# A change to a kernel

A Trainium2 kernel in Tile for eight cores. Each change is traced through the code before it is run; then its result is given, and at the end why.

## The inputs

From the reference program:

~~~python
kernel_name = 'mk_metaformer_d1_conv_nchw384_r4_bbacc4'
~~~

The reference program's inputs, by name, type and shape, before any split over the cores:

~~~text
x: bfloat16 [4, 96, 56, 56]
L0_conv_xl: bfloat16 [1]
L0_conv_qkv_w: bfloat16 [288, 96]
L0_conv_proj_w: bfloat16 [96, 96]
L0_conv_proj_b: bfloat16 [96]
L0_ffn_gate_w: bfloat16 [96, 4]
L0_ffn_gate_b: bfloat16 [4]
L0_ffn_w1: bfloat16 [4, 96, 384]
L0_ffn_b1: bfloat16 [4, 384]
L0_ffn_w2: bfloat16 [4, 384, 96]
L0_ffn_b2: bfloat16 [4, 96]
~~~

## The kernel

This version passes the check below.

~~~python
import numpy as np
import ml_dtypes
import concourse.bass as bass
import concourse.tile as tile
from concourse import mybir
from concourse.libnrt import PhysicalAddress, ArmIdentity
from concourse.replica_groups import get_dma_mask_from_physical
F32 = mybir.dt.float32
BF16 = mybir.dt.bfloat16
ALU = mybir.AluOpType
ACT = mybir.ActivationFunctionType
AX = mybir.AxisListType
C = 96
NT = 14
P = 112
NW = 49
WARM = (6, 3, 14, 0, 10, 8, 0, 3, 3, 2)
def input_shard_spec():
    return {"x": (("core_a", "core_b"), None, "hbm", None)}
def _consts():
    cols = {}
    parts = []
    off = 0
    def add(name, a):
        nonlocal off
        full = np.zeros((128, a.shape[1]), np.float32)
        full[: a.shape[0]] = a
        cols[name] = (off, off + a.shape[1], a.shape[0])
        off += a.shape[1]
        parts.append(full)
    add("c96", 96.0 * np.eye(96) - 1.0)
    add("ident", np.eye(128))
    add("ones", np.ones((128, 1)))
    p = np.arange(P)
    j = (p % 56) // 8
    k = np.arange(27) % 9
    ok = (k[None, :] >= j[:, None]) & (k[None, :] <= j[:, None] + 2)
    add("p7", (j[:, None] == np.arange(7)[None, :]) / 64.0)
    cols["early"] = (0, off, 128)
    hd = np.arange(96) // 12
    add("hm", (hd[:, None] == np.arange(8)[None, :]).astype(np.float32))
    add("dg", (np.arange(52)[:, None] // 4 == np.arange(13)[None, :]).astype(np.float32))
    add("mask", np.tile(np.where(ok, 0.0, -1e30), (1, 14)))
    g = np.zeros((6, 9))
    g[1:6, 1:8] = 1
    add("ing", g.reshape(1, 54))
    return np.concatenate(parts, 1).astype(ml_dtypes.bfloat16), cols
def kernel(tc, ins, outs):
    nc = tc.nc
    out = outs[0]
    arr, cols = _consts()
    NCC = arr.shape[1]
    ctab = nc.inline_tensor(arr, name="consttab")
    x_d = ins["x"][0].rearrange("c h w -> c (h w)")
    by_logical = {ArmIdentity(q, n=128).logical: ArmIdentity(q, n=128).pa for q in range(128)}
    with tc.sbuf_pool(name="sb", bufs=1) as sb, tc.psum_pool(name="ps", bufs=1) as ps, (
        tc.manual_schedule(
            engines={
                mybir.EngineType.PE, mybir.EngineType.Activation, mybir.EngineType.DVE
            }
        )
    ):
        nc.scalar.preload_act_table_set("natural_log_exp_and_others")
        def bank(b, name, shape, dt=F32):
            return ps.tile(shape, dt, name=name, offset=2048 * b)
        wz = sb.tile([128, 512], BF16, name="wz")
        nc.vector.memset(wz[:], 0.0)
        def warm(n, cols=512, b=7):
            w = bank(b, "warm", [128, 512])
            for _ in range(n):
                nc.tensor.matmul(
                    w[:, 0:cols], wz[:, 0:128], wz[:, 0:cols], start=True, stop=True
                )
        warm(7)
        XN = sb.tile([C, 1568], BF16, name="XN")
        cst = sb.tile([128, NCC], BF16, name="cst")
        ne = cols["early"][1]
        nc.sync.dma_start(out=XN[:, 0:784], in_=x_d[:, 0:784])
        nc.scalar.dma_start(out=XN[:, 784:], in_=x_d[:, 784:])
        nc.sync.dma_start(out=cst[:, :ne], in_=ctab[:, 0:ne])
        nc.scalar.dma_start(out=cst[:, ne:], in_=ctab[:, ne:])
        def cc(name, rows=None):
            a, b, r = cols[name]
            return cst[: (rows or r), a:b]
        qkvw = sb.tile([C, 3, C], BF16, name="qkvw")
        qv = ins["L0_conv_qkv_w"].rearrange("(h s d) c -> s h d c", s=3, d=12)
        pw = sb.tile([C, C], BF16, name="pw")
        gwt = sb.tile([C, 4], BF16, name="gwt")
        pbt = sb.tile([C, 1], BF16, name="pbt")
        gbt = sb.tile([128, 4], BF16, name="gbt")
        nc.sync.dma_start(out=gwt[:], in_=ins["L0_ffn_gate_w"][:, :])
        for s in range(3):
            nc.sync.dma_start(out=qkvw[:, s, :], in_=qv[s])
        nc.sync.dma_start(out=pw[:], in_=ins["L0_conv_proj_w"][:, :])
        nc.sync.dma_start(out=pbt[:], in_=ins["L0_conv_proj_b"].rearrange("(c o) -> c o", o=1))
        nc.sync.dma_start(
            out=gbt[:],
            in_=ins["L0_ffn_gate_b"].rearrange("(o e) -> o e", o=1).broadcast_to([128, 4]),
        )
        W1 = sb.tile([C + 1, 4, 384], BF16, name="W1")
        nc.sync.dma_start(out=W1[0:C], in_=ins["L0_ffn_w1"].rearrange("e d h -> d e h"))
        nc.sync.dma_start(
            out=W1[C : C + 1], in_=ins["L0_ffn_b1"].rearrange("(o e) h -> o e h", o=1)
        )
        W2 = sb.tile([128, 4, 3, C], BF16, name="W2")
        for e in range(4):
            nc.sync.dma_start(
                out=W2[:, e], in_=ins["L0_ffn_w2"][e].rearrange("(k p) d -> p k d", p=128)
            )
        B2 = sb.tile([52, C], BF16, name="B2")
        nc.sync.dma_start(
            out=B2[:], in_=ins["L0_ffn_b2"][:, :].unsqueeze(0).broadcast_to([13, 4, C])
        )
        pid_sp = nc.sync.partition_id()
        pid_dve = nc.vector.partition_id()
        half = pid_dve % 2
        other = (pid_dve + 1) % 2
        def const(name, v):
            t = sb.tile([128, 1], F32, name=name)
            nc.vector.memset(t[:], v)
            return t
        eps1 = const("eps1", 1e-6)
        eps2 = const("eps2", 1e-5)
        sfp = sb.tile([C, 6, 9], BF16, name="sfp")
        nc.vector.memset(sfp[:], 0.0)
        XO = sb.tile([C, 1664], BF16, name="XO")
        AT = sb.tile([54, 1664], BF16, name="AT")
        sq2 = sb.tile([C, 1664], BF16, name="sq2")
        TT = sb.tile([C + 1, 1568], BF16, name="TT")
        for t in (XO, AT, sq2):
            nc.gpsimd.memset(t[:, 1568:], 0.0)
        Sown = sb.tile([C, 7, 2, 7], F32, name="Sown")
        nc.gpsimd.memset(Sown[:], 0.0)
        Srec = sb.tile([C, 7, 2, 7], F32, name="Srec")
        nc.gpsimd.memset(Srec[:, 0:2], 0.0)
        igt = sb.tile([C, 105], BF16, name="igt")
        nc.gpsimd.memset(igt[:, 104:105], 1.0)
        qm = sb.tile([C, 9, 36], BF16, name="qm")
        nc.gpsimd.memset(qm[:], 0.0)
        aT = sb.tile([NW, 8, 6, 9], BF16, name="aT")
        nc.gpsimd.memset(aT[:], 0.0)
        Ad = sb.tile([P, 4 * 225], BF16, name="Ad")
        nc.gpsimd.memset(Ad[:], 0.0)
        nc.gpsimd.tensor_copy(igt[:, 0:96], cc("ident")[:C, :C])
        nc.gpsimd.memset(TT[C : C + 1, :], 1.0)
        Wvm = sb.tile([C, 8, C], BF16, name="Wvm")
        nc.gpsimd.tensor_tensor(
            Wvm[:],
            qkvw[:, 2, :].unsqueeze(1).broadcast_to([C, 8, C]),
            cc("hm").unsqueeze(2).broadcast_to([C, 8, C]),
            ALU.mult,
        )
        def swap(recv, pairs):
            with tc.collective(
                replica_groups=[list(range(8))], shared_outs=[recv], sems=1,
                alternate_barrier_sems=True,
            ) as col:
                (sem,) = col.sems
                for arm in tc.SwitchCoreId([mybir.EngineType.Pool], n=128):
                    rank = arm.logical % 8
                    peer = by_logical[arm.logical - rank + (rank ^ 1)]
                    for to, of in pairs:
                        col.remote_dma(
                            to, of, remote_sem=sem, pid=peer.pnc, routing_id=peer.rid,
                            dma_engine_mask=get_dma_mask_from_physical(
                                arm.pa.phys, peer.phys
                            ),
                        )
                    n = bin(get_dma_mask_from_physical(peer.phys, arm.pa.phys)).count("1")
                    col.wait_inc(sem, n * len(pairs), acquire=[recv])
        GR = ((0, 448), (448, 896), (896, 1344), (1344, 1568))
        offs = (half * 1120, half * 224 + 448, other * 672 + 224, other * 1344)
        for (a, b), off in zip(GR, offs):
            nc.vector.tensor_copy(XO[:, a:b], XN[:, bass.ds(off, b - a)])
        xcs = sb.tile([P, NT, 97], BF16, name="xcs")
        rs = sb.tile([P, NT], F32, name="rs")
        lnv = sb.tile([P, NT], F32, name="lnv")
        prs = sb.tile([P, NT, 7], BF16, name="prs")
        pss = bank(5, "pss", [P, NT])
        psf = bank(6, "psf", [C, 28])
        def tiles(q):
            return range(4 * q, min(4 * q + 4, NT))
        def ssum(q, sq):
            for t, i in enumerate(tiles(q)):
                nc.tensor.matmul(
                    pss[:, i : i + 1], sq[:, t * P : (t + 1) * P], cc("ones")[:C, :],
                    start=True, stop=True,
                )
        sqs = []
        for q, (a, b) in enumerate(GR):
            n = (b - a) // P
            pxc = bank(q % 3, "pxc", [C, 512])[:, 0 : b - a]
            pxt = bank(3 + q % 2, "pxt", [P, 512])[:, 0 : 96 * n].rearrange(
                "p (t c) -> p t c", c=96
            )
            nc.tensor.matmul(pxc, cc("c96", C), XO[:, a:b], start=True, stop=True)
            for t, i in enumerate(tiles(q)):
                nc.tensor.matmul(
                    pxt[:, t, :], XO[:, i * P : (i + 1) * P], cc("c96", C),
                    start=True, stop=True,
                )
            sq = sb.tile([C, 448], BF16, name="sq", tag="sq", bufs=4)
            nc.scalar.activation(sq[:, : b - a], pxc, ACT.Square, scale=1.0 / 96.0)
            nc.vector.tensor_scalar(
                xcs[:, 4 * q : 4 * q + n, 0:96], pxt, 1.0 / 96.0, None, ALU.mult
            )
            if q:
                ssum(q - 1, sqs[-1])
            sqs.append(sq)
        pgc = bank(1, "pgc", [C, 4])
        nc.tensor.matmul(pgc[:], cc("c96", C), gwt[:], start=True, stop=True)
        psw = bank(2, "psw", [C, 2, C])
        for s in range(2):
            nc.tensor.matmul(
                psw[:, s, :], qkvw[:, s, :], cc("ident")[:C, :C], start=True, stop=True
            )
        ssum(3, sqs[3])
        nc.scalar.activation(lnv[:], pss[:], ACT.Ln, bias=eps1[:P], scale=1.0 / 96.0)
        nc.scalar.activation(rs[:], lnv[:], ACT.Exp, scale=-0.5)
        nc.scalar.activation(xcs[:, :, 96:97], lnv[:].unsqueeze(2), ACT.Exp, scale=0.5)
        nc.scalar.copy(igt[:, 96:100], pgc[:])
        wT = sb.tile([C, 2, C], BF16, name="wT")
        nc.scalar.copy(wT[:], psw[:])
        warm(WARM[0], 256)
        nc.vector.tensor_tensor(
            prs[:],
            cc("p7", P).unsqueeze(1).broadcast_to([P, NT, 7]),
            rs[:].unsqueeze(2).broadcast_to([P, NT, 7]),
            ALU.mult,
        )
        for q in (3, 2, 1, 0):
            for i in tiles(q):
                nc.tensor.matmul(
                    psf[:, 7 * q : 7 * q + 7], xcs[:, i, 0:96], prs[:, i, :],
                    start=(i == 12), stop=True, skip_group_check=True,
                )
        sfs = sb.tile([C, 2, 7], F32, name="sfs")
        sfr = sb.tile([C, 2, 7], F32, name="sfr")
        nc.vector.tensor_copy(sfs[:], psf[:, 14:28].rearrange("c (a b) -> c a b", b=7))
        swap(sfr[:], [(sfr[:], sfs[:])])
        nc.vector.tensor_copy(
            sfp[:, 1:4, 1:8], psf[:, 0:21].rearrange("c (a b) -> c a b", b=7)
        )
        nc.vector.tensor_tensor(igt[:, 100:104], pgc[:], igt[:, 96:100], ALU.subtract)
        rss = sb.tile([P, NT], F32, name="rss")
        nc.vector.tensor_scalar(rss[:], rs[:], float(C) ** -0.5, None, ALU.mult)
        WV = sb.tile([C, 8, 105], BF16, name="WV")
        warm(WARM[1], 256)
        NE = 105
        psp = bank(0, "psp", [C, NE])
        nc.tensor.matmul(psp[:], pw[:], igt[:], start=True, stop=True)
        psb = bank(1, "psb", [1, NE])
        nc.tensor.matmul(psb[:], pbt[:], igt[:], start=True, stop=True)
        pT = sb.tile([C, NE], BF16, name="pT")
        nc.scalar.copy(pT[:], psp[:])
        pbe = sb.tile([1, NE], BF16, name="pbe")
        nc.scalar.copy(pbe[:], psb[:])
        nc.vector.tensor_tensor(sfp[:, 4, 1:8], sfs[:, 1, :], sfr[:, 1, :], ALU.add)
        nc.vector.tensor_copy(sfp[:, 5, 1:8], sfr[:, 0, :])
        warm(WARM[9], 256)
        E = sb.tile([P, NT, 27], F32, name="E")
        sm = sb.tile([P, NT], F32, name="sm")
        rsum = sb.tile([P, NT], F32, name="rsum")
        Ars = sb.tile([P, NT, 27], BF16, name="Ars")
        w = sb.tile([P, NT], F32, name="w")
        mx = sb.tile([P, NT], F32, name="mx")
        HG = ((0, 7), (7, 14))
        pls = []
        for g, (t0, t1) in enumerate(HG):
            n = t1 - t0
            pl = bank(3 + g, "pl", [P, 512])[:, 0 : 27 * n]
            nc.tensor.matmul(
                pl, cc("ident")[:P, :P], cc("mask", P)[:, 0 : 27 * n],
                start=True, stop=True, skip_group_check=True,
            )
            pl3 = pl.rearrange("p (t k) -> p t k", k=27)
            for i in range(t0, t1):
                q = i // 4
                nc.tensor.matmul(
                    pl3[:, i - t0, :],
                    XO[:, i * P : (i + 1) * P],
                    sfp[:, q : q + 3, :].rearrange("c a b -> c (a b)"),
                    start=False, stop=True, skip_group_check=True,
                )
            pls.append(pl3)
        pwvs = []
        for g in range(2):
            pwv = bank((2, 0)[g], "pwv", [C, 4, NE])
            for h in range(4):
                nc.tensor.matmul(
                    pwv[:, h, :], Wvm[:, 4 * g + h, :], pT[:], start=True, stop=True
                )
            pwvs.append(pwv)
        warm(WARM[2], 256)
        d = sb.tile([P, NT, 27], F32, name="d")
        def b27(a):
            return a.unsqueeze(2).broadcast_to([P, 7, 27])
        for g, (t0, t1) in enumerate(HG):
            gs = slice(t0, t1)
            nc.vector.tensor_reduce(mx[:, gs], pls[g], AX.X, ALU.max)
            nc.vector.tensor_tensor(d[:, gs, :], pls[g], b27(mx[:, gs]), ALU.subtract)
            nc.vector.tensor_tensor(d[:, gs, :], d[:, gs, :], b27(rss[:, gs]), ALU.mult)
            nc.scalar.activation(E[:, gs, :], d[:, gs, :], ACT.Exp)
        g0, g1 = (slice(a, b) for a, b in HG)
        nc.vector.tensor_reduce(sm[:, g0], E[:, g0, :], AX.X, ALU.add)
        nc.vector.reciprocal(rsum[:, g0], sm[:, g0])
        nc.vector.tensor_reduce(sm[:, g1], E[:, g1, :], AX.X, ALU.add)
        nc.vector.tensor_tensor(w[:, g0], rsum[:, g0], rs[:, g0], ALU.mult)
        nc.vector.reciprocal(rsum[:, g1], sm[:, g1])
        nc.vector.tensor_tensor(Ars[:, g0, :], E[:, g0, :], b27(w[:, g0]), ALU.mult)
        nc.vector.tensor_tensor(w[:, g1], rsum[:, g1], rs[:, g1], ALU.mult)
        nc.vector.tensor_tensor(Ars[:, g1, :], E[:, g1, :], b27(w[:, g1]), ALU.mult)
        pSA = bank(5, "pSA", [C, 2, 64])
        for g, (t0, t1) in enumerate(HG):
            for v in range(2):
                for i in range(t0, t1):
                    q = i // 4
                    lhs = xcs[:, i, 0:96] if v == 0 else xcs[:, i, 96:97].broadcast_to([P, C])
                    nc.tensor.matmul(
                        pSA[:, v, 9 * q : 9 * q + 27], lhs, Ars[:, i, :],
                        start=(i == 0 and v == 0), stop=True, skip_group_check=True,
                    )
        for g in range(2):
            nc.scalar.copy(WV[:, 4 * g : 4 * g + 4, :], pwvs[g][:])
        band = Ad[:].rearrange("p (q y) -> p q y", y=225)[:, :, 0:216].rearrange(
            "p q (t k) -> p q t k", k=54
        )[:, :, :, 0:27]
        nc.vector.tensor_tensor(
            band[:, 0:3],
            E[:, 0:12, :].rearrange("p (q t) k -> p q t k", t=4),
            rsum[:, 0:12].rearrange("p (q t) -> p q t", t=4)
            .unsqueeze(3).broadcast_to([P, 3, 4, 27]),
            ALU.mult,
        )
        nc.vector.tensor_tensor(
            band[:, 3, 0:2],
            E[:, 12:14, :],
            rsum[:, 12:14].unsqueeze(2).broadcast_to([P, 2, 27]),
            ALU.mult,
        )
        inner = (
            pSA[:, :, 0:54].rearrange("c v (a b) -> c a v b", b=9)[:, 1:6, :, 1:8]
        )
        Ssend = sb.tile([C, 5, 2, 7], F32, name="Ssend")
        nc.vector.tensor_copy(Ssend[:, ::-1], inner)
        swap(Srec[:, 2:7], [(Srec[:, 2:7], Ssend[:])])
        nc.scalar.copy(Sown[:, 0:5, 0, :], inner[:, :, 0, :])
        nc.scalar.activation(Sown[:, 0:5, 1, :], inner[:, :, 1, :], ACT.Copy, bias=1e-12)
        B2blk = sb.tile([52, 13, C], BF16, name="B2blk")
        nc.gpsimd.tensor_tensor(
            B2blk[:],
            B2[:].unsqueeze(1).broadcast_to([52, 13, C]),
            cc("dg").unsqueeze(2).broadcast_to([52, 13, C]),
            ALU.mult,
        )
        for g in range(2):
            ptr = bank((6, 0)[g], "ptr", [54, 784], BF16)
            for t in range(7):
                i = 7 * g + t
                nc.tensor.transpose(
                    ptr[:, t * P : t * P + P], Ad[:, 54 * i : 54 * i + 54], cc("ident")[:P, :P]
                )
            if g == 0:
                nc.scalar.copy(AT[:, 0:784], ptr[:])
            else:
                nc.vector.tensor_copy(AT[:, 784:1568], ptr[:])
        warm(WARM[4], 256)
        St = sb.tile([C, 7, 2, 7], F32, name="St")
        nc.vector.tensor_tensor(St[:], Sown[:], Srec[:], ALU.add)
        ra = sb.tile([C, 7, 7], F32, name="ra")
        nc.vector.reciprocal(ra[:], St[:, :, 1, :])
        sft = sb.tile([C, 7, 7], BF16, name="sft")
        nc.vector.tensor_tensor(sft[:], St[:, :, 0, :], ra[:], ALU.mult)
        sfl = sft[:].rearrange("c a b -> c (a b)")
        pq = bank(1, "pq", [C, 35])
        pk = bank(2, "pk", [C, NW])
        nc.tensor.matmul(pq[:], wT[:, 0, :], sfl[:, 0:35], start=True, stop=True)
        nc.tensor.matmul(pk[:], wT[:, 1, :], sfl, start=True, stop=True)
        nc.vector.scalar_tensor_tensor(
            qm[:, 0:8, 0:35],
            pq[:].unsqueeze(1).broadcast_to([C, 8, 35]),
            12.0 ** -0.5,
            cc("hm").unsqueeze(2).broadcast_to([C, 8, 35]),
            ALU.mult, ALU.mult,
        )
        kb = sb.tile([C, NW], BF16, name="kb")
        nc.scalar.copy(kb[:], pk[:])
        VP8 = sb.tile([NW, 8, NE], BF16, name="VP8")
        for g in range(2):
            pvp = bank((3, 4)[g], "pvp", [NW, 4, NE])
            nc.tensor.matmul(
                pvp[:].rearrange("n h o -> n (h o)"), sfl,
                WV[:, 4 * g : 4 * g + 4, :].rearrange("c h o -> c (h o)"),
                start=True, stop=True,
            )
            nc.scalar.copy(VP8[:, 4 * g : 4 * g + 4, :], pvp[:])
        G = 108
        plg = bank(5, "plg", [G, 3, NW])
        for i in range(3):
            nc.tensor.matmul(
                plg[:, i, :], qm[:, 3 * i : 3 * i + 3, :].rearrange("c a b -> c (a b)"), kb[:],
                start=True, stop=True,
            )
        NTK = 13
        LCH = ((0, 512), (512, 1024), (1024, 1536), (1536, 1568))
        CH = ((0, 512), (512, 1024), (1024, 1344), (1344, 1568))
        TL = [(128 * t, 128) for t in range(10)] + [(1280, 64), (1344, 128), (1472, 96)]
        CT = ((0, 4), (4, 8), (8, 11), (11, 13))
        L = [bank((1, 2, 0)[k], f"L{k}", [C, 512]) for k in range(3)]
        sx = bank(6, "sx", [128, 512])
        pg = sx[:, 0:104].rearrange("p (t g) -> p t g", g=8)
        pxd = sx[:C, 128:160]
        pxs = [L[0][:], L[1][:], L[2][:], pxd]
        for k in range(3):
            a, b = LCH[k]
            nc.tensor.matmul(pxs[k], cc("c96", C), XO[:, a:b], start=True, stop=False)
        for t, (a, n) in enumerate(TL):
            nc.tensor.matmul(
                pg[:, t, :], XO[:, a : a + 128], igt[:, 96:104],
                start=(t == 0), stop=True, skip_group_check=True,
            )
        nc.tensor.matmul(
            pxd, cc("c96", C), XO[:, 1536:1568], start=False, stop=True, skip_group_check=True
        )
        warm(WARM[5], 256)
        amx = sb.tile([G, 3], F32, name="amx")
        nc.vector.tensor_reduce(amx[:], plg[:], AX.X, ALU.max, negate=True)
        ae = sb.tile([G, 3, NW], F32, name="ae")
        asm = sb.tile([G, 3], F32, name="asm")
        for i in range(3):
            nc.scalar.activation(
                ae[:, i, :], plg[:, i, :], ACT.Exp, bias=amx[:, i : i + 1],
                accum_out=asm[:, i : i + 1],
            )
        nc.vector.reciprocal(asm[:], asm[:])
        at = sb.tile([G, 3, NW], BF16, name="at")
        nc.vector.tensor_tensor(
            at[:], ae[:], asm[:].unsqueeze(2).broadcast_to([G, 3, NW]), ALU.mult
        )
        patA = bank(3, "patA", [NW, 2, G], BF16)
        patB = bank(4, "patB", [NW, G], BF16)
        for i in range(2):
            nc.tensor.transpose(patA[:, i, :], at[:, i, :], cc("ident")[:G, :G])
        nc.tensor.transpose(patB[:], at[:, 2, :], cc("ident")[:G, :G])
        def heads(a, n):
            return a.rearrange("n (h m) -> n h m", m=36)[:, 0:n, 0:35].rearrange(
                "n h (a b) -> n h a b", b=7
            )
        nc.vector.tensor_copy(
            aT[:, 0:6, 1:6, 1:8], heads(patA[:].rearrange("n g m -> n (g m)"), 6)
        )
        nc.scalar.copy(aT[:, 6:8, 1:6, 1:8], heads(patB[:], 2))
        ppo = bank(5, "ppo", [54, NE])
        nc.tensor.matmul(ppo[:], cc("ing"), pbe[:], start=True, stop=False)
        warm(WARM[6], 256)
        for h in (6, 7, 0, 1, 2, 3, 4, 5):
            nc.tensor.matmul(
                ppo[:], aT[:, h].rearrange("n a b -> n (a b)"), VP8[:, h, :],
                start=False, stop=(h == 5),
            )
        warm(WARM[7], 256)
        poc = sb.tile([54, C], BF16, name="poc")
        nc.vector.tensor_scalar(
            poc[:], ppo[:, 0:96], 96.0, ppo[:, 104:105], ALU.mult, ALU.subtract
        )
        po = sb.tile([54, NE], BF16, name="po")
        nc.scalar.copy(po[:], ppo[:])
        for k in (1, 0, 2):
            a, b = LCH[k]
            nc.tensor.matmul(pxs[k], poc[:], AT[:, a:b], start=False, stop=True)
        nc.tensor.matmul(
            pxd, poc[:], AT[:, 1536:1568], start=False, stop=True, skip_group_check=True
        )
        for t, (a, n) in enumerate(TL):
            nc.tensor.matmul(
                pg[:, t, :], AT[:, a : a + 128], po[:, 96:104],
                start=False, stop=True, skip_group_check=True,
            )
        x2c = sb.tile([C, 1568], BF16, name="x2c")
        def center(k):
            a, b = LCH[k]
            nc.vector.tensor_scalar(x2c[:, a:b], pxs[k], 1.0 / 96.0, None, ALU.mult)
        for k in (0, 2, 3):
            a, b = LCH[k]
            nc.scalar.activation(sq2[:, a:b], pxs[k], ACT.Square, scale=1.0 / 96.0)
        center(1)
        nc.vector.tensor_tensor(sq2[:, 512:1024], x2c[:, 512:1024], x2c[:, 512:1024], ALU.mult)
        center(0)
        center(3)
        px5 = bank(5, "px5", [128, 512])
        warm(6, 256)
        pss2 = px5[:, 0:NTK]
        for t in (0, 1, 2, 3, 4, 5, 6, 7, 8, 9, 10, 11, 12):
            a = TL[t][0]
            nc.tensor.matmul(
                pss2[:, t : t + 1], sq2[:, a : a + 128], cc("ones")[:C, :],
                start=True, stop=True,
            )
        ln2 = sb.tile([128, NTK], F32, name="ln2")
        nc.scalar.activation(ln2[:], pss2, ACT.Ln, bias=eps2[:], scale=1.0 / 96.0)
        rsb = sb.tile([128, NTK], BF16, name="rsb")
        nc.scalar.activation(rsb[:], ln2[:], ACT.Exp, scale=-0.5)
        rsn = sb.tile([128, NTK], F32, name="rsn")
        nc.scalar.activation(rsn[:], ln2[:], ACT.Exp, scale=-0.5)
        prb = [bank((3, 4, 7)[k], f"prb{k}", [C, 512]) for k in range(3)]
        prb.append(px5[:C, 64:96])
        warm(WARM[8], 256)
        for t, (a, n) in enumerate(TL):
            for k, (la, lb) in enumerate(LCH):
                lo, hi = max(a, la), min(a + n, lb)
                if lo < hi:
                    nc.tensor.matmul(
                        prb[k][:, lo - la : hi - la],
                        rsb[:, t : t + 1].broadcast_to([128, C]),
                        cc("ident")[:, lo - a : hi - a], start=True, stop=True,
                    )
        def t4(name):
            return sb.tile([128, NTK, 4], F32, name=name)
        def b14(a):
            return a.unsqueeze(2).broadcast_to([128, NTK, 4])
        def norm(k):
            a, b = LCH[k]
            nc.vector.tensor_tensor(TT[0:C, a:b], prb[k][:, : b - a], x2c[:, a:b], ALU.mult)
        g0 = t4("g0")
        nc.vector.tensor_copy(g0[:], pg[:, :, 0:4])
        center(2)
        g1 = t4("g1")
        nc.vector.tensor_tensor(g1[:], pg[:, :, 4:8], g0[:], ALU.add)
        nc.vector.scalar_tensor_tensor(
            g1[:], g1[:], 1.0 / 96.0, b14(rsn[:]), ALU.mult, ALU.mult
        )
        nc.vector.tensor_tensor(
            g1[:], g1[:], gbt[:].unsqueeze(1).broadcast_to([128, NTK, 4]), ALU.add
        )
        gm = sb.tile([128, NTK], F32, name="gm")
        nc.vector.tensor_reduce(gm[:], g1[:], AX.X, ALU.max)
        nc.vector.tensor_tensor(g1[:], g1[:], b14(gm[:]), ALU.subtract)
        norm(0)
        ge = t4("ge")
        nc.scalar.activation(ge[:], g1[:], ACT.Exp)
        M = t4("M")
        MT = sb.tile([52, 128], BF16, name="MT")
        g2 = t4("g2")
        nc.vector.tensor_scalar(g2[:], g1[:], 0.0, -1e30, ALU.is_ge, ALU.mult)
        nc.vector.tensor_tensor(g2[:], g2[:], g1[:], ALU.add)
        norm(1)
        nc.vector.tensor_reduce(gm[:], g2[:], AX.X, ALU.max)
        nc.vector.tensor_tensor(g2[:], g1[:], b14(gm[:]), ALU.is_ge)
        gz = sb.tile([128, NTK], F32, name="gz")
        nc.vector.tensor_reduce(gz[:], ge[:], AX.X, ALU.add)
        nc.vector.tensor_tensor(g2[:], g2[:], ge[:], ALU.mult)
        gs2 = sb.tile([128, NTK], F32, name="gs2")
        nc.vector.tensor_reduce(gs2[:], g2[:], AX.X, ALU.add)
        norm(3)
        nc.vector.scalar_tensor_tensor(gs2[:], gz[:], 1e-9, gs2[:], ALU.mult, ALU.add)
        nc.vector.reciprocal(gs2[:], gs2[:])
        nc.vector.tensor_tensor(M[:], g2[:], b14(gs2[:]), ALU.mult)
        norm(2)
        Mb = sb.tile([128, NTK, 4], BF16, name="Mb")
        nc.vector.tensor_copy(Mb[:], M[:])
        warm(0, 256)
        land = sb.tile([C, 8, 1344], BF16, name="land")
        land3 = sb.tile([C, 4, 2, 224], BF16, name="land3")
        osb = sb.tile([C, 1568], BF16, name="osb")
        small = [0]
        def sbank(name, shape, dt=F32):
            small[0] ^= 1
            return bank(6 + small[0], name, shape, dt)
        def gate_bias():
            pmt = sbank("pmt", [52, 128], BF16)
            nc.tensor.transpose(pmt[:], Mb[:].rearrange("p t e -> p (t e)"), cc("ident"))
            nc.vector.tensor_copy(MT[:], pmt[:])
        acc = {}
        def first_half(i, k, e):
            a, b = CH[k]
            n = b - a
            big = bank(3 * (i % 2), "big", [128, 3, 512])
            for j in range(3):
                nc.tensor.matmul(
                    big[:, j, 0:n], W1[:, e, j * 128 : (j + 1) * 128], TT[:, a:b],
                    start=True, stop=True,
                )
            h = sb.tile([128, 3, 512], BF16, name="h", tag="h", bufs=3)
            nc.scalar.activation(h[:, :, 0:n], big[:, :, 0:n], ACT.Gelu)
            return h
        def second_half(k, e, h):
            if e == 0:
                acc[k] = (
                    sb.tile([128, 4, C], F32, name="acc", tag="acc", bufs=2),
                    sb.tile([128, 4, C], BF16, name="accb", tag="accb", bufs=2),
                )
            ac, acb = acc[k]
            py = sbank("py", [128, 4, C])
            t0, t1 = CT[k]
            for t in range(t0, t1):
                a, m = TL[t]
                c0 = a - CH[k][0]
                for j in range(3):
                    nc.tensor.matmul(
                        py[:m, t - t0, :], h[:, j, c0 : c0 + m], W2[:, e, j, :],
                        start=(j == 0), stop=(j == 2),
                    )
            for t in range(t0, t1):
                m = TL[t][1]
                u = t - t0
                gcol = M[:m, t, e : e + 1]
                if e == 0:
                    nc.vector.tensor_scalar(ac[:m, u, :], py[:m, u, :], gcol, None, ALU.mult)
                else:
                    dst = acb if e == 3 else ac
                    nc.vector.scalar_tensor_tensor(
                        dst[:m, u, :], py[:m, u, :], gcol, ac[:m, u, :], ALU.mult, ALU.add
                    )
        def finish(k):
            a, b = CH[k]
            acb = acc[k][1]
            pf = sbank("pf", [C, 512])
            t0, t1 = CT[k]
            nc.tensor.matmul(
                pf[:, : b - a], po[:, 0:96], AT[:, a:b], start=True, stop=True,
                skip_group_check=True,
            )
            for t in range(t0, t1):
                m = TL[t][1]
                c0 = TL[t][0] - a
                nc.tensor.matmul(
                    pf[:, c0 : c0 + m], B2blk[:, t, :], MT[:, :m],
                    start=False, stop=True, skip_group_check=True,
                )
            for t in range(t0, t1):
                m = TL[t][1]
                c0 = TL[t][0] - a
                nc.tensor.matmul(
                    pf[:, c0 : c0 + m], acb[:m, t - t0, :], cc("ident")[:m, :m],
                    start=False, stop=True, skip_group_check=True,
                )
            nc.vector.tensor_tensor(osb[:, a:b], pf[:, : b - a], XO[:, a:b], ALU.add)
        steps = [(k, e) for k in range(4) for e in range(4)]
        hs = {}
        for i, (k, e) in enumerate(steps):
            hs[i] = first_half(i, k, e)
            if i >= 1:
                second_half(*steps[i - 1], hs[i - 1])
            if i == 2:
                gate_bias()
            if i >= 2 and steps[i - 2][1] == 3:
                finish(steps[i - 2][0])
        second_half(*steps[-1], hs[15])
        finish(3)
        with tc.collective(
            replica_groups=[list(range(8))], shared_outs=[land[:], land3[:]], sems=4
        ) as col:
            sems = col.sems
            for arm in tc.SwitchCoreId([mybir.EngineType.Pool], n=128):
                rank = arm.logical % 8
                base = arm.logical - rank
                dst = by_logical[base]
                if rank == 0:
                    col.wait_entry_barrier(synchronizes=[land[:], land3[:]])
                for g, (a, b) in enumerate(GR):
                    to = land[:, rank, a:b] if g < 3 else land3[:, rank // 2, rank % 2, :]
                    if rank == 0:
                        nc.gpsimd.tensor_copy(to, osb[:, a:b])
                        tot = sum(
                            bin(get_dma_mask_from_physical(
                                by_logical[base + q].phys, dst.phys)).count("1")
                            for q in range(1, 8)
                        )
                        col.wait_inc(
                            sems[g], tot, acquire=[land[:, :, a:b] if g < 3 else land3[:]]
                        )
                    else:
                        mask = get_dma_mask_from_physical(arm.pa.phys, dst.phys)
                        col.remote_dma(
                            to, osb[:, a:b],
                            remote_sem=sems[g], pid=dst.pnc, routing_id=dst.rid,
                            dma_engine_mask=mask,
                        )
            o = out.rearrange("i c h w -> c i (h w)")
            lv = land[:].rearrange("c (i h) t -> c i h t", h=2)
            for g, (a, b) in enumerate(GR[:3]):
                for hh in range(2):
                    d = a if hh == 0 else 3136 - b
                    nc.sync.dma_start(
                        out=o[:, :, d : d + b - a], in_=lv[:, :, hh, a:b], cond=(pid_sp == 0)
                    )
            nc.sync.dma_start(
                out=o[:, :, 1344:1792], in_=land3[:].rearrange("c i h t -> c i (h t)"),
                cond=(pid_sp == 0),
            )
~~~

## The check

Each version is built for the chip and then run in the instruction-level simulator with its race detector on. The run must end, and the outputs must be finite and agree with the reference within bounds. A version can fail by a data race, a semaphore race, a deadlock, NaN or inf, wrong values, a read of memory that it has not written, or a refusal by the build. The simulator fills memory that was never written with NaN and refuses most reads of bytes that still belong to an earlier tile. Tile gives a tile its slot at its first write; tiles of one tag take their slots in the order in which the code first writes them, while other ready work may be reordered; a deadlock over slots is found when the kernel is built.

## Change 1, to the kernel above

~~~diff
--- before.py
+++ after.py
@@ -14,7 +14,7 @@
 NT = 14
 P = 112
 NW = 49
-WARM = (6, 3, 14, 0, 10, 8, 0, 3, 3, 2)
+WARM = (5, 3, 12, 0, 5, 6, 0, 2, 3, 2)
 def input_shard_spec():
     return {"x": (("core_a", "core_b"), None, "hbm", None)}
 def _consts():
@@ -107,9 +107,10 @@
             nc.sync.dma_start(
                 out=W2[:, e], in_=ins["L0_ffn_w2"][e].rearrange("(k p) d -> p k d", p=128)
             )
-        B2 = sb.tile([52, C], BF16, name="B2")
+        B2 = sb.tile([65, C], BF16, name="B2")
+        nc.gpsimd.memset(B2[:], 0.0)
         nc.sync.dma_start(
-            out=B2[:], in_=ins["L0_ffn_b2"][:, :].unsqueeze(0).broadcast_to([13, 4, C])
+            out=B2[:52], in_=ins["L0_ffn_b2"][:, :].unsqueeze(0).broadcast_to([13, 4, C])
         )
         pid_sp = nc.sync.partition_id()
         pid_dve = nc.vector.partition_id()
@@ -124,11 +125,13 @@
         sfp = sb.tile([C, 6, 9], BF16, name="sfp")
         nc.vector.memset(sfp[:], 0.0)
         XO = sb.tile([C, 1664], BF16, name="XO")
-        AT = sb.tile([54, 1664], BF16, name="AT")
+        AT = sb.tile([65, 1664], BF16, name="AT")
         sq2 = sb.tile([C, 1664], BF16, name="sq2")
         TT = sb.tile([C + 1, 1568], BF16, name="TT")
-        for t in (XO, AT, sq2):
+        for t in (XO, sq2):
             nc.gpsimd.memset(t[:, 1568:], 0.0)
+        xcs = sb.tile([P, NT, 128], BF16, name="xcs")
+        sq1 = sb.tile([C, 1600], BF16, name="sq1")
         Sown = sb.tile([C, 7, 2, 7], F32, name="Sown")
         nc.gpsimd.memset(Sown[:], 0.0)
         Srec = sb.tile([C, 7, 2, 7], F32, name="Srec")
@@ -141,6 +144,14 @@
         nc.gpsimd.memset(aT[:], 0.0)
         Ad = sb.tile([P, 4 * 225], BF16, name="Ad")
         nc.gpsimd.memset(Ad[:], 0.0)
+        po = sb.tile([65, 105], BF16, name="po")
+        poc = sb.tile([65, C], BF16, name="poc")
+        MT = sb.tile([65, 128], BF16, name="MT")
+        for t in (po, poc, MT):
+            nc.gpsimd.memset(t[:], 0.0)
+        nc.gpsimd.memset(AT[:], 0.0)
+        nc.gpsimd.memset(xcs[:, :, 97:128], 0.0)
+        nc.gpsimd.memset(sq1[:, 1568:], 0.0)
         nc.gpsimd.tensor_copy(igt[:, 0:96], cc("ident")[:C, :C])
         nc.gpsimd.memset(TT[C : C + 1, :], 1.0)
         Wvm = sb.tile([C, 8, C], BF16, name="Wvm")
@@ -172,41 +183,38 @@
         offs = (half * 1120, half * 224 + 448, other * 672 + 224, other * 1344)
         for (a, b), off in zip(GR, offs):
             nc.vector.tensor_copy(XO[:, a:b], XN[:, bass.ds(off, b - a)])
-        xcs = sb.tile([P, NT, 97], BF16, name="xcs")
         rs = sb.tile([P, NT], F32, name="rs")
         lnv = sb.tile([P, NT], F32, name="lnv")
         prs = sb.tile([P, NT, 7], BF16, name="prs")
-        pss = bank(5, "pss", [P, NT])
-        psf = bank(6, "psf", [C, 28])
+        pss = bank(5, "pss", [128, NT])
+        psf = bank(6, "psf", [128, 28])
         def tiles(q):
             return range(4 * q, min(4 * q + 4, NT))
-        def ssum(q, sq):
-            for t, i in enumerate(tiles(q)):
-                nc.tensor.matmul(
-                    pss[:, i : i + 1], sq[:, t * P : (t + 1) * P], cc("ones")[:C, :],
+        def ssum(q):
+            for i in tiles(q):
+                nc.tensor.matmul(
+                    pss[:, i : i + 1], sq1[:, i * P : i * P + 128], cc("ones")[:C, :],
                     start=True, stop=True,
                 )
-        sqs = []
         for q, (a, b) in enumerate(GR):
             n = (b - a) // P
             pxc = bank(q % 3, "pxc", [C, 512])[:, 0 : b - a]
-            pxt = bank(3 + q % 2, "pxt", [P, 512])[:, 0 : 96 * n].rearrange(
+            pxt = bank(3 + q % 2, "pxt", [128, 512])[:, 0 : 96 * n].rearrange(
                 "p (t c) -> p t c", c=96
             )
             nc.tensor.matmul(pxc, cc("c96", C), XO[:, a:b], start=True, stop=True)
             for t, i in enumerate(tiles(q)):
                 nc.tensor.matmul(
-                    pxt[:, t, :], XO[:, i * P : (i + 1) * P], cc("c96", C),
+                    pxt[:, t, :], XO[:, i * P : i * P + 128], cc("c96", C),
                     start=True, stop=True,
                 )
-            sq = sb.tile([C, 448], BF16, name="sq", tag="sq", bufs=4)
-            nc.scalar.activation(sq[:, : b - a], pxc, ACT.Square, scale=1.0 / 96.0)
+            nc.scalar.activation(sq1[:, a:b], pxc, ACT.Square, scale=1.0 / 96.0)
             nc.vector.tensor_scalar(
-                xcs[:, 4 * q : 4 * q + n, 0:96], pxt, 1.0 / 96.0, None, ALU.mult
-            )
-            if q:
-                ssum(q - 1, sqs[-1])
-            sqs.append(sq)
+                xcs[:, 4 * q : 4 * q + n, 0:96], pxt[:P], 1.0 / 96.0, None, ALU.mult
+            )
+            if q > 1:
+                ssum(q - 2)
+        ssum(2)
         pgc = bank(1, "pgc", [C, 4])
         nc.tensor.matmul(pgc[:], cc("c96", C), gwt[:], start=True, stop=True)
         psw = bank(2, "psw", [C, 2, C])
@@ -214,8 +222,8 @@
             nc.tensor.matmul(
                 psw[:, s, :], qkvw[:, s, :], cc("ident")[:C, :C], start=True, stop=True
             )
-        ssum(3, sqs[3])
-        nc.scalar.activation(lnv[:], pss[:], ACT.Ln, bias=eps1[:P], scale=1.0 / 96.0)
+        ssum(3)
+        nc.scalar.activation(lnv[:], pss[:P], ACT.Ln, bias=eps1[:P], scale=1.0 / 96.0)
         nc.scalar.activation(rs[:], lnv[:], ACT.Exp, scale=-0.5)
         nc.scalar.activation(xcs[:, :, 96:97], lnv[:].unsqueeze(2), ACT.Exp, scale=0.5)
         nc.scalar.copy(igt[:, 96:100], pgc[:])
@@ -231,15 +239,15 @@
         for q in (3, 2, 1, 0):
             for i in tiles(q):
                 nc.tensor.matmul(
-                    psf[:, 7 * q : 7 * q + 7], xcs[:, i, 0:96], prs[:, i, :],
+                    psf[:, 7 * q : 7 * q + 7], xcs[:, i, :], prs[:, i, :],
                     start=(i == 12), stop=True, skip_group_check=True,
                 )
         sfs = sb.tile([C, 2, 7], F32, name="sfs")
         sfr = sb.tile([C, 2, 7], F32, name="sfr")
-        nc.vector.tensor_copy(sfs[:], psf[:, 14:28].rearrange("c (a b) -> c a b", b=7))
+        nc.vector.tensor_copy(sfs[:], psf[:C, 14:28].rearrange("c (a b) -> c a b", b=7))
         swap(sfr[:], [(sfr[:], sfs[:])])
         nc.vector.tensor_copy(
-            sfp[:, 1:4, 1:8], psf[:, 0:21].rearrange("c (a b) -> c a b", b=7)
+            sfp[:, 1:4, 1:8], psf[:C, 0:21].rearrange("c (a b) -> c a b", b=7)
         )
         nc.vector.tensor_tensor(igt[:, 100:104], pgc[:], igt[:, 96:100], ALU.subtract)
         rss = sb.tile([P, NT], F32, name="rss")
@@ -268,9 +276,9 @@
         pls = []
         for g, (t0, t1) in enumerate(HG):
             n = t1 - t0
-            pl = bank(3 + g, "pl", [P, 512])[:, 0 : 27 * n]
-            nc.tensor.matmul(
-                pl, cc("ident")[:P, :P], cc("mask", P)[:, 0 : 27 * n],
+            pl = bank(3 + g, "pl", [128, 512])[:, 0 : 27 * n]
+            nc.tensor.matmul(
+                pl, cc("ident")[:P, :], cc("mask", P)[:, 0 : 27 * n],
                 start=True, stop=True, skip_group_check=True,
             )
             pl3 = pl.rearrange("p (t k) -> p t k", k=27)
@@ -278,11 +286,11 @@
                 q = i // 4
                 nc.tensor.matmul(
                     pl3[:, i - t0, :],
-                    XO[:, i * P : (i + 1) * P],
+                    XO[:, i * P : i * P + 128],
                     sfp[:, q : q + 3, :].rearrange("c a b -> c (a b)"),
                     start=False, stop=True, skip_group_check=True,
                 )
-            pls.append(pl3)
+            pls.append(pl3[:P])
         pwvs = []
         for g in range(2):
             pwv = bank((2, 0)[g], "pwv", [C, 4, NE])
@@ -295,13 +303,14 @@
         d = sb.tile([P, NT, 27], F32, name="d")
         def b27(a):
             return a.unsqueeze(2).broadcast_to([P, 7, 27])
-        for g, (t0, t1) in enumerate(HG):
-            gs = slice(t0, t1)
-            nc.vector.tensor_reduce(mx[:, gs], pls[g], AX.X, ALU.max)
-            nc.vector.tensor_tensor(d[:, gs, :], pls[g], b27(mx[:, gs]), ALU.subtract)
+        g0, g1 = (slice(a, b) for a, b in HG)
+        for gs, pl3 in zip((g0, g1), pls):
+            nc.vector.tensor_reduce(mx[:, gs], pl3, AX.X, ALU.max)
+        for gs, pl3 in zip((g0, g1), pls):
+            nc.vector.tensor_tensor(d[:, gs, :], pl3, b27(mx[:, gs]), ALU.subtract)
+        for gs in (g0, g1):
             nc.vector.tensor_tensor(d[:, gs, :], d[:, gs, :], b27(rss[:, gs]), ALU.mult)
             nc.scalar.activation(E[:, gs, :], d[:, gs, :], ACT.Exp)
-        g0, g1 = (slice(a, b) for a, b in HG)
         nc.vector.tensor_reduce(sm[:, g0], E[:, g0, :], AX.X, ALU.add)
         nc.vector.reciprocal(rsum[:, g0], sm[:, g0])
         nc.vector.tensor_reduce(sm[:, g1], E[:, g1, :], AX.X, ALU.add)
@@ -310,12 +319,12 @@
         nc.vector.tensor_tensor(Ars[:, g0, :], E[:, g0, :], b27(w[:, g0]), ALU.mult)
         nc.vector.tensor_tensor(w[:, g1], rsum[:, g1], rs[:, g1], ALU.mult)
         nc.vector.tensor_tensor(Ars[:, g1, :], E[:, g1, :], b27(w[:, g1]), ALU.mult)
-        pSA = bank(5, "pSA", [C, 2, 64])
+        pSA = bank(5, "pSA", [128, 2, 64])
         for g, (t0, t1) in enumerate(HG):
             for v in range(2):
                 for i in range(t0, t1):
                     q = i // 4
-                    lhs = xcs[:, i, 0:96] if v == 0 else xcs[:, i, 96:97].broadcast_to([P, C])
+                    lhs = xcs[:, i, :] if v == 0 else xcs[:, i, 96:97].broadcast_to([P, 128])
                     nc.tensor.matmul(
                         pSA[:, v, 9 * q : 9 * q + 27], lhs, Ars[:, i, :],
                         start=(i == 0 and v == 0), stop=True, skip_group_check=True,
@@ -339,18 +348,18 @@
             ALU.mult,
         )
         inner = (
-            pSA[:, :, 0:54].rearrange("c v (a b) -> c a v b", b=9)[:, 1:6, :, 1:8]
+            pSA[:C, :, 0:54].rearrange("c v (a b) -> c a v b", b=9)[:, 1:6, :, 1:8]
         )
         Ssend = sb.tile([C, 5, 2, 7], F32, name="Ssend")
         nc.vector.tensor_copy(Ssend[:, ::-1], inner)
         swap(Srec[:, 2:7], [(Srec[:, 2:7], Ssend[:])])
         nc.scalar.copy(Sown[:, 0:5, 0, :], inner[:, :, 0, :])
         nc.scalar.activation(Sown[:, 0:5, 1, :], inner[:, :, 1, :], ACT.Copy, bias=1e-12)
-        B2blk = sb.tile([52, 13, C], BF16, name="B2blk")
+        B2blk = sb.tile([65, 13, C], BF16, name="B2blk")
         nc.gpsimd.tensor_tensor(
             B2blk[:],
-            B2[:].unsqueeze(1).broadcast_to([52, 13, C]),
-            cc("dg").unsqueeze(2).broadcast_to([52, 13, C]),
+            B2[:].unsqueeze(1).broadcast_to([65, 13, C]),
+            cc("dg", 65).unsqueeze(2).broadcast_to([65, 13, C]),
             ALU.mult,
         )
         for g in range(2):
@@ -360,10 +369,7 @@
                 nc.tensor.transpose(
                     ptr[:, t * P : t * P + P], Ad[:, 54 * i : 54 * i + 54], cc("ident")[:P, :P]
                 )
-            if g == 0:
-                nc.scalar.copy(AT[:, 0:784], ptr[:])
-            else:
-                nc.vector.tensor_copy(AT[:, 784:1568], ptr[:])
+            nc.scalar.copy(AT[:54, 784 * g : 784 * g + 784], ptr[:])
         warm(WARM[4], 256)
         St = sb.tile([C, 7, 2, 7], F32, name="St")
         nc.vector.tensor_tensor(St[:], Sown[:], Srec[:], ALU.add)
@@ -459,12 +465,10 @@
                 start=False, stop=(h == 5),
             )
         warm(WARM[7], 256)
-        poc = sb.tile([54, C], BF16, name="poc")
         nc.vector.tensor_scalar(
-            poc[:], ppo[:, 0:96], 96.0, ppo[:, 104:105], ALU.mult, ALU.subtract
-        )
-        po = sb.tile([54, NE], BF16, name="po")
-        nc.scalar.copy(po[:], ppo[:])
+            poc[:54], ppo[:, 0:96], 96.0, ppo[:, 104:105], ALU.mult, ALU.subtract
+        )
+        nc.scalar.copy(po[:54], ppo[:])
         for k in (1, 0, 2):
             a, b = LCH[k]
             nc.tensor.matmul(pxs[k], poc[:], AT[:, a:b], start=False, stop=True)
@@ -488,7 +492,7 @@
         center(0)
         center(3)
         px5 = bank(5, "px5", [128, 512])
-        warm(6, 256)
+        warm(5, 256)
         pss2 = px5[:, 0:NTK]
         for t in (0, 1, 2, 3, 4, 5, 6, 7, 8, 9, 10, 11, 12):
             a = TL[t][0]
@@ -536,10 +540,10 @@
         nc.vector.tensor_reduce(gm[:], g1[:], AX.X, ALU.max)
         nc.vector.tensor_tensor(g1[:], g1[:], b14(gm[:]), ALU.subtract)
         norm(0)
+        norm(3)
         ge = t4("ge")
         nc.scalar.activation(ge[:], g1[:], ACT.Exp)
         M = t4("M")
-        MT = sb.tile([52, 128], BF16, name="MT")
         g2 = t4("g2")
         nc.vector.tensor_scalar(g2[:], g1[:], 0.0, -1e30, ALU.is_ge, ALU.mult)
         nc.vector.tensor_tensor(g2[:], g2[:], g1[:], ALU.add)
@@ -551,7 +555,6 @@
         nc.vector.tensor_tensor(g2[:], g2[:], ge[:], ALU.mult)
         gs2 = sb.tile([128, NTK], F32, name="gs2")
         nc.vector.tensor_reduce(gs2[:], g2[:], AX.X, ALU.add)
-        norm(3)
         nc.vector.scalar_tensor_tensor(gs2[:], gz[:], 1e-9, gs2[:], ALU.mult, ALU.add)
         nc.vector.reciprocal(gs2[:], gs2[:])
         nc.vector.tensor_tensor(M[:], g2[:], b14(gs2[:]), ALU.mult)
@@ -567,10 +570,11 @@
             small[0] ^= 1
             return bank(6 + small[0], name, shape, dt)
         def gate_bias():
-            pmt = sbank("pmt", [52, 128], BF16)
+            pmt = bank(7, "pmt", [52, 128], BF16)
             nc.tensor.transpose(pmt[:], Mb[:].rearrange("p t e -> p (t e)"), cc("ident"))
-            nc.vector.tensor_copy(MT[:], pmt[:])
+            nc.vector.tensor_copy(MT[:52], pmt[:])
         acc = {}
+        H = [sb.tile([128, 3, 512], BF16, name=f"h{j}") for j in range(3)]
         def first_half(i, k, e):
             a, b = CH[k]
             n = b - a
@@ -580,7 +584,7 @@
                     big[:, j, 0:n], W1[:, e, j * 128 : (j + 1) * 128], TT[:, a:b],
                     start=True, stop=True,
                 )
-            h = sb.tile([128, 3, 512], BF16, name="h", tag="h", bufs=3)
+            h = H[i % 3]
             nc.scalar.activation(h[:, :, 0:n], big[:, :, 0:n], ACT.Gelu)
             return h
         def second_half(k, e, h):
@@ -597,7 +601,7 @@
                 c0 = a - CH[k][0]
                 for j in range(3):
                     nc.tensor.matmul(
-                        py[:m, t - t0, :], h[:, j, c0 : c0 + m], W2[:, e, j, :],
+                        py[:, t - t0, :], h[:, j, c0 : c0 + 128], W2[:, e, j, :],
                         start=(j == 0), stop=(j == 2),
                     )
             for t in range(t0, t1):
@@ -639,12 +643,12 @@
         hs = {}
         for i, (k, e) in enumerate(steps):
             hs[i] = first_half(i, k, e)
+            if i >= 2 and steps[i - 2][1] == 3:
+                finish(steps[i - 2][0])
             if i >= 1:
                 second_half(*steps[i - 1], hs[i - 1])
-            if i == 2:
+            if i == 1:
                 gate_bias()
-            if i >= 2 and steps[i - 2][1] == 3:
-                finish(steps[i - 2][0])
         second_half(*steps[-1], hs[15])
         finish(3)
         with tc.collective(
~~~

### Trace

1. The hunks in order.
 - `WARM`: smaller counts of dummy matmuls into bank 7.
 - `B2` becomes 65 rows, with a Pool memset before its DMA. `AT` becomes 65 rows. `xcs` (128 columns) and a new `sq1` [96, 1600] are declared early.
 - `po`, `poc` and `MT` become 65 rows, declared early and zeroed on Pool, with `AT`, `xcs[:, :, 97:128]` and `sq1[:, 1568:]`.
 - `pss`, `psf`, `pxt`, `pl`, `pSA` become 128 partitions, with 128-wide stationary reads. `ssum` runs two groups late and the `sq` tag goes.
 - Softmax DVE ops are reordered. `B2blk` is 65 rows. Both `AT` copies go to ScalarE.
 - `poc`/`po` writes go to `[:54]`, `warm(6` becomes `warm(5`, and `norm(3)` moves up.
 - `pmt` takes fixed bank 7, the list `H` replaces the `h` tag, `py` is written on 128 partitions, `finish` precedes `second_half`, and `gate_bias` runs at i == 1.

2. Does a widened `XO` read reach unwritten bytes? `XO[:, i * P : i * P + 128]` at i=0 reads 0:128, at i=3 336:464 and at i=13 1456:1584. All four `tensor_copy(XO[:, a:b]...)` are emitted before the loop and cover 0:1568. `for t in (XO, sq2)` still zeroes 1568:1664. `AT` left that loop but has its own whole-tile memset.

3. Does `sq1` reach the next group too early? Group q of `sq1` is written in trip q. `if q > 1: ssum(q - 2)` issues ssum(0) in trip 2; its last tile, i=3, needs 336:464, and 448:464 came in trip 1. In trip 3 ssum(1) has i=7 reading 784:912, and 896:912 came in trip 2. `ssum(2)` after the loop has i=11 reading 1232:1360, written in trips 2 and 3. `ssum(3)` at i=13 reads to 1584, inside 1600; 1568:1600 is the Pool memset. Every writer is earlier in the code, so Tile records each edge.

4. Shapes of the squares and transposes. A stationary [96, 128] with a moving `ones` [96, 1] writes `pss[:, i : i + 1]`, 128 by 1. Consumers slice `pss[:P]`, giving 112 rows like `lnv`. `pxt[:, t, :]` is 128 by 96 and is read as `pxt[:P]`; the destination has 112 rows. The extra 16 rows hold finite values that nobody reads.

5. Is column 96 or 97:128 of `xcs` unwritten at the `psf` matmul? Columns 0:96 come from DVE, 96:97 from the ACT Exp emitted ahead of the `psf` loop, and 97:128 from Pool. All three precede it in code. `psf` is [128, 28]: output 128 by 7 matches.

6. Accumulation flags with the wider M. In `psf` the first matmul is i=12 with start true. The Trainium skill's PSUM page says such a matmul clears the bits of the bank over the quadrants written, now all four; i=13 adds in columns 21:28, and later groups find clear bits and overwrite. In `pSA` the start is at i=0, v=0. Columns 9q:9q+27 reach 54, and v=1 sits 64 columns on with bits clear. Both v forms write 128 rows, so coverage is equal.

7. The mask matmul: stationary `cc("ident")[:P, :]` is 112 by 128, moving is 112 by 189, output 128 by 189. Rows 112:128 receive zeros, then the `XO` matmuls add with start false on the same 128 rows. `pls` holds `pl3[:P]`, matching `mx` and `d`.

8. Softmax order: both maxima, both subtractions, then multiply and Exp per half. `rss` is written earlier. `g0, g1` now appear before first use and still feed the sums; the later `g0 = t4("g0")` comes after the last slice use.

9. The 65-row contractions. `poc`, `po[:, 0:96]`, `po[:, 96:104]`, `B2blk[:, t, :]`, `MT[:, :m]` and `AT[...]` all start at partition 0 with 65 rows, so each pair agrees. Rows 54:65 of `AT`, `po` and `poc` are zero from whole-tile memsets; writers touch `[:54]`. `MT` has rows 52:65 zero. `cc("dg", 65)` reads `cst[:65]`; `add` pads to 128 zero rows and the DMA loads all of them. `B2[52:65]` is zero. The padding adds 0·0 and cannot give NaN.

10. Is the memset ordered with the later writer? `nc.gpsimd.memset(B2[:], 0.0)` overlaps the DMA into `B2[:52]`, a WAW that Tile orders with a semaphore; likewise Pool to ACT on `AT` and `po`, and Pool to DVE on `poc` and `MT`. Pool touches only SBUF here. No edge points back: the memsets depend on nothing, so no cycle with the swaps arises.

11. `AT` copies on ACT: `ptr` g=0 is in bank 6, after `psf`'s DVE readers; g=1 is in bank 0, after `pwv` g=1, which the earlier `WV` copies drain on ACT. PE then writes `sx` and L[2] there after those copies. For these copies ACT needs `Ad`, the transposes ahead of it and Pool's memset of `AT`, all earlier in the code, so the manual orders hold no cycle.

12. `H`: could three names share one slot? `const` creates `eps1` and `eps2` through one variable `t` with `bufs=1`, both live together, so explicit names separate tiles. Trip 0 writes h0, trip 1 h1, trip 2 h2, trip 3 rewrites h0, whose reader `second_half(0)` was emitted in trip 1. A WAR edge suffices.

13. Does `h[:, j, c0 : c0 + 128]` read unwritten columns? For k=0 and 1, c0 is at most 384, ending at 512 of 512. For k=2, t=10: c0=256, reading 256:384 with only 320 new columns. Trips 5, 6, 7 wrote all 512 columns of h2, h0, h1, and trip 8 uses h2, so 320:384 holds old finite Gelu values. For k=3, t=12: c0=128, reading 128:256 with 224 new; the rest is from k=2. These become output rows 64:128 or 96:128 of `py`, and readers take `py[:m]`. The same tile owns the bytes, so no foreign-data refusal either.

14. Banks in the tail. second_half(0) takes 7, `pmt` 7, second_half(1) 6, second_half(2) 7, second_half(3) 6, finish(0) 7, second_half(4) 6. `pmt` follows `py` in bank 7: the transpose waits for the DVE reads of `py`, which sit before the `MT` copy in DVE order. `Mb` is complete before the loop. `MT` is written in trip 1, first read in trip 5.

15. `finish` first: in trip 5 finish(0) needs `acc[0]`, completed by second_half(3) in trip 4; `acc[1]` is created afterwards. Two buffers suffice: acc[2] comes in trip 9 after finish(1), which frees nothing late. finish(3) follows the last second_half.

16. `norm(3)` earlier: it reads `prb[3]` (all matmuls already issued) and x2c 1536:1568 from `center(3)`, already emitted. `TT` row 96 stays from Pool. Fewer `warm` matmuls change no data.

17. Space: `sq1` adds 3200 bytes, `xcs` 868, and the four `sq` buffers free 3584; growth is about half a KiB per partition.

18. Weighing: no fault survived. The riskiest access is the stale-column read of `h` at k=2 and 3; it is closed by the 512-wide writes into the same `H` tiles in trips 5 to 7 and by `py[:m, u, :]`. The forecast is a pass, with residual doubt over builder details not visible.

Verdict before the run: it passes the check (chance of passing: 88 in 100).

### Result

The version passed the check.

## Why change 1 passed

A near version read memory that it had not written, or went out of bounds:

~~~text
concourse.bass_interp.WorkerFailure: Worker process crashed during simulation: 1 (exit code 1), 2 (exit code 1), 3 (exit code 1), 4 (exit code 1), 5 (exit code 1), 6 (exit code 1), 7 (exit code 1), 8 (exit code 1)
Worker 1 raised RuntimeError: Attempt to read data for sbuf tensor h_1328 (id: 92) accessed memory that's potentially conflicting with
- h_1246 (line 586, id: 87)
(The other workers' errors are in this exception's `raised`, and on stderr.)
~~~

From that version to this one:

~~~diff
--- before.py
+++ after.py
@@ -575,4 +575,5 @@
             nc.vector.tensor_copy(MT[:52], pmt[:])
         acc = {}
+        H = [sb.tile([128, 3, 512], BF16, name=f"h{j}") for j in range(3)]
         def first_half(i, k, e):
             a, b = CH[k]
@@ -584,5 +585,5 @@
                     start=True, stop=True,
                 )
-            h = sb.tile([128, 3, 512], BF16, name="h", tag="h", bufs=3)
+            h = H[i % 3]
             nc.scalar.activation(h[:, :, 0:n], big[:, :, 0:n], ACT.Gelu)
             return h
~~~

The riskiest new access is the widened stationary read `h[:, j, c0 : c0 + 128]` written to `py[:, t - t0, :]`. For t=10, c0=256, so it reads 256:384 while the Gelu of a k=2 step writes only 0:320. For t=12, c0=128, so it reads 128:256 of 224 new columns.

With `h = sb.tile([128, 3, 512], BF16, name="h", tag="h", bufs=3)`, each trip makes a new tile. Columns 320:384 of its slot then still belong to an earlier tile. The near version's message says this: a read of `h_1328` meets bytes "potentially conflicting with" `h_1246`. The message does not give the trip; likely it is the first k=2 step, the first with a short group.

`H = [sb.tile([128, 3, 512], BF16, name=f"h{j}") for j in range(3)]` with `h = H[i % 3]` makes three tiles that live through the loop. Trips 5, 6 and 7 wrote all 512 columns of h2, h0 and h1, so in trips 8 to 15 the surplus columns are the same tile's own finite values. They reach only `py` rows 64 and up or 96 and up, and the readers take `py[:m, u, :]`. The rule comes from the check's text and the message: the simulator refuses most reads of bytes that still belong to an earlier tile, this matmul's read of `h` among them.

The trace in hindsight. Step 13 decided it, with step 12 on the three separate names; it names both the stale columns and the tile ownership that the near version lacks. Step 15 is loose: "acc[2] comes in trip 9 after finish(1), which frees nothing late" is right on the order, since finish(1) and second_half(8) both fall in trip 9, but with two buffers the slot that acc[2] takes is that of acc[0], whose last reader is finish(0) in trip 5. Recounted: c0 of 256 and 128, the 3200, 868 and 3584 bytes, and the bank sequence of step 14 all hold. The pass settles the final doubt about unseen builder details for the build and the simulator; no run on a chip is shown.

To carry over. When a matmul operand is widened past the columns that the current trip writes, check whether the surplus bytes belong to the same tile or to an earlier tile of a rotating tag.
